# A change to a kernel

A Trainium2 kernel in raw Bass. Each change is traced through the code before it is run; then its result is given, and at the end why.

## The inputs

From the reference program:

~~~python
kernel_name = 'mk_adaln_d1_jaxref_r8_b07b06'
~~~

The reference program's inputs, by name, type and shape:

~~~text
L0_attn_x: float32 [4, 1024, 128]
L0_attn_A_log: float32 [128, 16]
L0_attn_B_param: float32 [128, 16]
L0_attn_C_param: float32 [128, 16]
L0_attn_log_dt: float32 [128]
L0_attn_in_w: float32 [256, 128]
L0_attn_in_b: float32 [256]
L0_attn_out_w: float32 [128, 128]
L0_attn_out_b: float32 [128]
L0_attn_ln_g: float32 [128]
L0_attn_ln_b: float32 [128]
L0_ffn_W_proj: float32 [128, 128]
L0_ffn_b_proj: float32 [128]
L0_ffn_W_gate: float32 [128, 8]
L0_ffn_W1: float32 [8, 128, 512]
L0_ffn_b1: float32 [8, 512]
L0_ffn_ln1_g: float32 [8, 512]
L0_ffn_ln1_b: float32 [8, 512]
L0_ffn_W2: float32 [8, 512, 128]
L0_ffn_b2: float32 [8, 128]
L0_ffn_ln_g: float32 [128]
L0_ffn_ln_b: float32 [128]
L0_c: float32 [4, 128]
L0_wmod: float32 [128, 768]
~~~

## The kernel

This version passes the check below. Parts that the changes do not touch are left out, as marked.

~~~python
import concourse.bass as bass
from concourse import mybir
from contextlib import ExitStack
FP32 = mybir.dt.float32
BF16 = mybir.dt.bfloat16
I32 = mybir.dt.int32
ALU = mybir.AluOpType
ACT = mybir.ActivationFunctionType
AX = mybir.AxisListType
P = 128
B, L, D = 4, 1024, 128
NS = 16
IC = L // P
NT = B * IC
HT = IC // 2
N = B * L
E, H = 8, 512
# ... lines 18 to 20 left out
QD = 32
JQ = P // QD
LN_EPS = 1e-5
LOG_LO = -18.420680743952367
PJ = D + E
# ... lines 26 to 37 left out
class Steps:
    def __init__(self, eng, sem):
        self.eng, self.sem, self.base, self.n = eng, sem, 0, 0
    def mark(self, ins):
        ins.then_inc(self.sem, 1)
        self.n += 1
        return self.now()
    def now(self):
        return self.base + self.n
    def settle(self, upto=None):
        self.eng.wait_ge(self.sem, self.now() if upto is None else upto)
# ... lines 49 to 54 left out
def adaln_program(nc, x, A_log, B_param, C_param, log_dt, in_w, in_b, out_w, out_b, ln_g, ln_b,
                  W_proj, b_proj, W_gate, W1, b1, ln1_g, ln1_b, W2, b2, f_ln_g, f_ln_b, c, wmod, out):
    k_pad = nc.dram_tensor("k_pad", [D, 2 * P], FP32, kind="Internal").ap()
    la_rows = nc.dram_tensor("la_rows", [D, NS], FP32, kind="Internal").ap()
    rows = nc.dram_tensor("rows", [N, 3 * D], FP32, kind="Internal").ap()
    out_rows = out.rearrange("b l d -> (b l) d")
    ctx = ExitStack()
    with ctx:
        def sb(name, shape, dt=FP32):
            return ctx.enter_context(nc.sbuf_tensor(name, shape, dt))
        def sem(name):
            return ctx.enter_context(nc.semaphore(name))
        X = sb("X", [P, B, IC, D])
# ... lines 68 to 70 left out
        BIG = sb("BIG", [P, TRING * 4 * JQ * P])
# ... lines 72 to 78 left out
        KN = BIG[:, 0:NS * P].rearrange("p (n l) -> p n l", n=NS)
        NR = sb("NR", [P, IC, D])
        NTt = sb("NTt", [P, IC, P])
        YT2 = V[:, 0:IC, :]
# ... lines 83 to 95 stand in the diff
        AL = sb("AL", [P, NS])
        BP = sb("BP", [P, NS])
# ... lines 98 to 101 left out
        LA32 = sb("LA32", [P, QD])
        CB32 = sb("CB32", [P, QD])
        LAT = sb("LAT", [P, QD])
        CBT = sb("CBT", [P, QD])
        AQ = sb("AQ", [P, QD])
        KP = sb("KP", [P, 2 * P])
        iota_d = sb("iota_d", [P, P])
        iota_d1 = sb("iota_d1", [P, P])
# ... lines 110 to 120 stand in the diff
        lngc = sb("lngc", [P, 1])
        lnbc = sb("lnbc", [P, 1])
# ... lines 123 to 132 stand in the diff
        part_in = sb("part_in", [3, 2 * D], BF16)
        part_out = sb("part_out", [3, D], BF16)
        part_pb = sb("part_pb", [3, B * PJ], BF16)
        below = sb("below", [3, 2])
# ... lines 137 to 201 left out
        st1 = sb("st1", [P, RING, 2, 6])
        mv1 = sb("mv1", [P, RING, 2, 2])
# ... lines 204 to 225 stand in the diff
        s_lb = sem("log_decay_broadcast")
        s_wst = sem("state_input_weights_ready")
        s_vl = sem("state_output_exponents_ready")
        s_v = sem("state_output_weights_ready")
        s_aq = sem("chunk_decay_ready")
        s_sbz = sem("block_states_zeroed")
# ... lines 232 to 241 stand in the diff
        s_r2e = sem("projection_weights_ready")
        s_gl = sem("final_gates_ready")
# ... lines 244 to 246 left out
        s_vx = sem("input_variances_ready")
        s_rx = sem("input_rstds_ready")
        s_vh = sem("modulated_variances_ready")
        s_rh = sem("modulated_rstds_ready")
        s_nb = sem("norm_shifts_ready")
# ... lines 252 to 297 left out
        s_x1 = sem("x1_ready")
        s_nl = sem("last_x1_rows_normed")
# ... lines 300 to 305 stand in the diff
            at = 2 if q in SPARE_BANK_UNITS else 6
            return PS[:, at:at + 2, :]
        def bc(ap, shape):
            return ap.to_broadcast(shape)
        def row_onehots(c):
            return nc.vector.tensor_tensor(OR[:, OHC * c:OHC * c + OHC], bc(iota_b[:].unsqueeze(1), [P, OHC, P]),
                                     bc(rowb[:, OHC * c:OHC * c + OHC].unsqueeze(2), [P, OHC, P]), ALU.is_equal)
        block = ctx.enter_context(nc.Block())
        @block.sync
        def _(sp):
            with nc.allow_non_contiguous_dma("small vectors"):
                for dst, src in ((AL[:], A_log), (LD[:], log_dt.rearrange("(d a) -> d a", a=1))):
                    sp.dma_start(dst, src).then_inc(s_ssm, 16)
# ... lines 319 to 334 stand in the diff
            sp.dma_start(Wst[:, 0:D * NS],
                         bass.AP(tensor=la_rows.tensor, offset=0, ap=[[0, P], [1, D * NS]])).then_inc(s_lb, 16)
            sp.wait_ge(s_kp, 1)
            sp.dma_start(k_pad, KP[:]).then_inc(s_kd, 16)
            for dst, src in ((gb1[:, 0, :], ln1_g.rearrange("e (k p) -> (e k) p", p=P)),
                             (gb1[:, 1, :], ln1_b.rearrange("e (k p) -> (e k) p", p=P)),
                             (b1n[:], b1.rearrange("e (k p) -> (e k) p", p=P)), (b2n[:], b2)):
                sp.dma_start(dst, src).then_inc(s_e, 16)
            for m, src in enumerate((f_ln_g, f_ln_b)):
                sp.dma_start(lngb[:, m, :], bass.AP(tensor=src.tensor, offset=0, ap=[[0, P], [1, D]])
                             ).then_inc(s_bc, 16)
            def toeplitz(k):
                for j in range(JQ):
                    src = bass.AP(tensor=k_pad.tensor, offset=(QD * j + 4 * k) * 2 * P,
                                  ap=[[1, P], [2 * P, 4], [1, P]])
                    sp.dma_start(T[:, SLOT[k], :, j, :], src).then_inc(s_t[k], 16)
            sp.wait_ge(s_kd, 16)
            for k in INSIDE[:TRING]:
                toeplitz(k)
            for k in range(TRING, 8):
                sp.wait_ge(s_in, k - TRING + 1)
                toeplitz(k)
            sp.wait_ge(s_y, 8)
            sp.dma_start(W1s, W1.rearrange("e d h -> d e h")).then_inc(s_w12, 16)
            sp.dma_start(W2s, W2.rearrange("e (k q) d -> q e k d", q=P)).then_inc(s_w12, 16)
            sp.wait_ge(s_b3, 2)
            for q in range(3):
                sp.dma_start(BR1[q:q + 1].rearrange("p e h -> p (e h)"), b1p[:, q, :]).then_inc(s_br, 16)
                sp.dma_start(BR2[q:q + 1].rearrange("p e d -> p (e d)"), b2p[:, q, :]).then_inc(s_br, 16)
            sp.wait_ge(s_gl, 1)
            for b in range(B):
                sp.dma_start(rows[b * L:(b + 1) * L, 2 * D:3 * D].rearrange("(i p) d -> p i d", p=P),
                             bc(GL[:, b:b + 1, :], [P, IC, D])).then_inc(s_xf, 16)
            for b in range(B):
                for h in range(2):
                    q, i = 2 * b + h, HT * h
                    at = b * L + i * P
                    sp.wait_ge(s_x1b, q + 1)
# ... lines 373 to 376 left out
                sp.wait_ge(s_pje, 2 * b + 2)
                sp.dma_start(rows[b * L:(b + 1) * L, 0:D].rearrange("(i p) d -> p i d", p=P),
                             XF[:, b * IC:(b + 1) * IC, :]).then_inc(s_xf, 16)
            sp.wait_ge(s_pre, 16 * 2 * B)
            for u in range(RING):
                sp.wait_ge(s_sc[u], 16 * (MAX_TILES // RING))
        @block.gpsimd
        def _(pool):
# ... lines 385 to 389 left out
            step.mark(g.memset(ident[:], 0.0))
# ... lines 391 to 393 left out
            count_up(part[:], 1, 0, 0, 1)
            count_up(left[:], 1, P - 1, 0, -1).then_inc(s_iota, 1)
            step.settle()
            g.affine_select(out=ident[:], in_=ident[:], pattern=[[-1, P]], compare_op=ALU.not_equal, fill=1.0,
# ... lines 398 to 403 stand in the diff
            pool.wait_ge(s_la, 2)
            def v_exponents(c):
                n = QD // 4
                g.tensor_tensor(V[:, c * n:c * n + n, :], bc(iota_d1[:].unsqueeze(1), [P, n, P]),
                                bc(LAT[:, c * n:c * n + n].unsqueeze(2), [P, n, P]), ALU.mult).then_inc(s_vl, 1)
            def rstd(w, h, ready, done, count):
                pool.wait_ge(ready, count)
                g.tensor_tensor(rs[:, w, h, :], ve[:, w, h, :], half[:, 0:HT], ALU.pow).then_inc(done, 1)
# ... lines 412 to 449 stand in the diff
            count_up(tiota_b[:], NT, 0, 1, 0)
            count_up(erev[:], E, E, -1, 0)
# ... lines 452 to 459 left out
            g.affine_select(out=lower[:], in_=onesb[:], pattern=[[1, P]], compare_op=ALU.is_gt, fill=0.0,
                            base=0, channel_multiplier=-1).then_inc(s_one, 1)
            pool.wait_ge(s_gl, 1)
            for q in range(2 * B):
# ... lines 464 to 468 left out
                g.tensor_tensor(Hh[:, u, i:i + HT], X[:, u, i:i + HT], bc(GLB[:, u:u + 1, :], [P, HT, D]),
                                ALU.add).then_inc(s_x1b, 1)
            for n, half_t in enumerate(HALVES):
                pool.wait_ge(s_ot, n + 1)
                g.tensor_tensor(OT[:, half_t, 1, :], OT[:, half_t, 0, :],
                                bc(tiota_b[:, half_t].unsqueeze(2), [P, NT // 2, MAX_TILES]),
                                ALU.mult).then_inc(s_ott, 1)
# ... lines 476 to 503 left out
        def _(act):
            a = nc.scalar
            with nc.allow_non_contiguous_dma("c transposed"):
# ... lines 507 to 537 stand in the diff
                q = 2 * b + h
                act.wait_ge(s_nb, before + q + 1)
                if clear:
                    act.wait_ge(turned, q - 1)
                for i in range(HT):
                    last = a.activation(NR[:, HT * h + i, :], tiles(src, b, h)[:, i, :], ACT.Identity,
                                        bias=nb[:, h, i:i + 1], scale=rs[:, 1, h, i:i + 1])
                last.then_inc(s_n, 1)
            def turned(b, h):
                act.wait_ge(s_tp, 2 * b + h + 1)
                a.copy(NTt[:, HT * h:HT * h + HT, :], PS[:, h, :]).then_inc(s_nt, 1)
            def split_uz(b, h):
                act.wait_ge(s_uz, 2 * b + h + 1)
                src = PS[:, 2 + 2 * h:4 + 2 * h, :].rearrange("p k (a c) -> p (k a) c", a=2)
# ... lines 552 to 558 stand in the diff
            split_uz(0, 0)
# ... lines 560 to 568 left out
            act.wait_ge(s_ptr, 2)
            a.copy(gb1T[:].rearrange("p m e k -> p (m e k)"), PS[:, 2, 0:2 * QD]).then_inc(s_etr, 1)
            act.wait_ge(s_vl, 4)
            a.activation(V[:], V[:], ACT.Exp).then_inc(s_v, 1)
# ... lines 573 to 580 left out
            for k in range(8):
# ... lines 582 to 584 left out
                dst = YS[:, k % 2, :, P - 1:P]
                dst = bass.AP(tensor=dst.tensor, offset=dst.offset, ap=[*dst.ap[:-1], [-1, P]])
                a.copy(dst, PS[:, k, :].rearrange("p (g q) -> p g q", g=4)).then_inc(s_ys, 1)
                if k == 1:
                    block_states(1)
            def gated(q):
# ... lines 591 to 594 left out
                a.copy(YT2[:, HT * h:HT * h + HT, :], PS[:, h, :]).then_inc(s_nt2, 1)
            def projected(q):
                act.wait_ge(s_pj, q + 1)
                src = proj_banks(q).rearrange("p k (a c) -> p (k a) c", a=2)
                a.copy(XF[:, HT * q:HT * q + HT, :], src[:, :, 0:D])
                a.copy(LG[:, HT * q:HT * q + HT, :], src[:, :, D:PJ]).then_inc(s_pje, 1)
# ... lines 601 to 618 left out
            for n, half_t in enumerate(HALVES):
                act.wait_ge(s_ot, n + 1)
                a.activation(OT[:, half_t, 2, :], OT[:, half_t, 0, :], ACT.Identity,
                             scale=part[:, 0:1]).then_inc(s_otp, 1)
            def copy_xt(t, u, first):
# ... lines 624 to 626 left out
                a.copy(XT[:, u, :], PS[:, 4, 0:P]).then_inc(s_xt, 1)
            def gelu(t, u, first):
# ... lines 629 to 632 left out
                for k in range(KC):
                    a.activation(AT[:, u, k, :], PS[:, 3, P * k:P * k + P], ACT.Gelu,
                                 bias=gb1T[:, 1, bass.ds(e, 1), k],
                                 scale=gb1T[:, 0, bass.ds(e, 1), k]).then_inc(s_a, 1)
# ... lines 637 to 649 left out
        def _(dve):
            v = nc.vector
            step = Steps(dve, s_dve)
            v.memset(LA32[:], 0.0)
            v.memset(CB32[:], 0.0)
            step.mark(v.memset(KP[:, P:2 * P], 0.0))
# ... lines 656 to 658 left out
            step.settle()
# ... lines 660 to 674 stand in the diff
                c = 4 * w + 2 * h
                v.memset(tick[:, c:c + 1], 0.0)
                for i in range(HT):
                    last = v.bn_stats(st[:, w, h, i, :], src[:, i, :])
                return last
            def row_means(w, h):
                c = 4 * w + 2 * h + 1
                v.memset(tick[:, c:c + 1], 0.0)
                for i in range(HT):
                    last = v.bn_aggr(mv[:, w, h, i, :], st[:, w, h, i, :])
                return last
            def row_vars(w, h):
                return v.tensor_scalar(ve[:, w, h, :], mv[:, w, h, :, 1], LN_EPS, None, ALU.add)
            def shifts(h):
                return v.scalar_tensor_tensor(nb[:, h, :], mv[:, 1, h, :, 0], -1.0, rs[:, 1, h, :],
# ... lines 690 to 715 stand in the diff
                    ins = v.scalar_tensor_tensor(dst[:, i, :], dst[:, i, :], rs[:, 0, h, i:i + 1], sa,
                                                 ALU.mult, ALU.add)
                shifted = step.mark(ins)
# ... lines 719 to 727 stand in the diff
                for m in range(2):
                    step.mark(v.tensor_copy(tmp, row))
                    step.settle()
                    step.mark(v.scalar_tensor_tensor(row, tmp, below[:, m:m + 1], row, ALU.mult, ALU.add))
                    step.settle()
# ... lines 733 to 754 stand in the diff
                modulate(b, 0)
# ... lines 756 to 758 left out
            step.mark(row_means(1, 1))
            step.settle()
# ... lines 761 to 788 stand in the diff
                step.settle()
# ... lines 790 to 803 left out
            three_parts(row_pb[:], part_pb[:], part_pb[:]).then_inc(s_r2e, 1)
            step.mark(v.memset(St[:, 0], 0.0))
            dve.wait_ge(s_aq, 1)
            for c2 in range(2):
# ... lines 808 to 819 left out
                v.tensor_tensor(S, S, bc(CBT[:, half_g].unsqueeze(2).unsqueeze(3), [P, 16, IC, B]),
                                ALU.mult).then_inc(s_st, 1)
# ... lines 822 to 827 left out
            for k in range(8):
                dve.wait_ge(s_yt, k + 1)
                zk = Z[:].rearrange("p i b (j g) -> p g j (i b)", g=QD)[:, 4 * k:4 * k + 4]
                src = PS[:, k, :].rearrange("p (g j m) -> p g j m", g=4, j=JQ)
                for g4 in range(4):
                    last = v.tensor_tensor(zk[:, g4], src[:, g4], zk[:, g4], ALU.mult)
                last.then_inc(s_yz, 1)
            def mixer_step(q, shift_earlier=True):
                b, h = q // 2, q % 2
                dve.wait_ge(s_op, q + 1)
                xb, hb = X[:, b, HT * h:HT * h + HT, :], Hh[:, b, HT * h:HT * h + HT, :]
                ps = PS[:, 2 + h, :].rearrange("p (i d) -> p i d", d=D)
                step.mark(v.tensor_tensor(ps, ps, hb, ALU.add))
# ... lines 841 to 847 stand in the diff
                step.settle()
                v.tensor_tensor(xb, ps, xb, ALU.add).then_inc(s_x1, 1)
# ... lines 850 to 852 left out
                step.mark(row_means(1, h))
                step.settle()
                row_vars(1, h).then_inc(s_vh, 1)
            def normed_here(q):
                h = q % 2
                dve.wait_ge(s_rh, 2 * B + q + 1)
# ... lines 859 to 973 left out
            def expert_step(t, k, rounds=None):
# ... lines 975 to 988 left out
                if not static or 1 <= t <= MAX_TILES:
# ... lines 990 to 992 left out
                    v.tensor_scalar(NH[:, w, :], PS[:, w, :], mv1[:, w, 0, 0:1], rs1[:, w, 0:1],
                                    ALU.subtract, ALU.mult).then_inc(s_nh, 1)
                token = XG[:, (k - RING - 1) % XRING]
                if final:
                    if rounds is not None:
                        dve.wait_ge(s_sc[w], 16 * rounds)
                    v.scalar_tensor_tensor(FO[:, w, :], PS[:, 5 + w, 0:D], mv1[:, w, 1, 0:1], token[:, 2 * D:3 * D],
                                           ALU.subtract, ALU.mult).then_inc(s_fo, 1)
# ... lines 1001 to 1006 left out
                if final:
                    dve.wait_ge(s_rsd1, t)
                    dve.wait_ge(s_fo, t - RING)
                    v.scalar_tensor_tensor(FO[:, w, :], FO[:, w, :], rs1[:, w, 1:2], token[:, D:2 * D],
                                           ALU.mult, ALU.add).then_inc(s_f, 1)
                if stats:
                    step.settle()
                    v.tensor_scalar(ve1[:, u, pairs], mv1[:, u, pairs, 1], LN_EPS, None, ALU.add).then_inc(s_var1, 1)
# ... lines 1015 to 1029 left out
        def _(pe):
            m = nc.tensor
            def fill(bank, rows, n):
# ... lines 1033 to 1069 stand in the diff
                pe.wait_ge(s_nt, q + 1)
                for i in range(HT):
                    dst = PS[:, 2 + 2 * h + i // 2, i % 2 * 256:i % 2 * 256 + 256]
# ... lines 1073 to 1083 stand in the diff
            with nc.tensor.Fori(1, B) as b:
                for h in range(2):
# ... lines 1086 to 1089 left out
            for b in range(B):
                last = m.matmul(pb_product(b), bc(cbsT[:, 0, b:b + 1], [P, 3]), WPG[:], start=True, stop=True)
            last.then_inc(s_r2, 1)
            pe.wait_ge(s_uze, 2 * B - 1)
            m.transpose(PS[:, 2, 0:QD], gb1[:, 0, :], ident[0:QD, 0:QD])
            m.transpose(PS[:, 2, QD:2 * QD], gb1[:, 1, :], ident[0:QD, 0:QD]).then_inc(s_ptr, 1)
            def inside(k):
                pe.wait_ge(s_t[k], 16 * JQ)
                for g in range(4 * k, 4 * k + 4):
                    for j in range(JQ):
                        last = m.matmul(PS[QD * j:QD * j + QD, k, g % 4 * P:g % 4 * P + P], Um[:, :, QD * j + g],
                                 T[:, SLOT[k], g % 4, j, :], start=(g % 4 == 0), stop=False, skip_group_check=True)
# ... lines 1102 to 1108 stand in the diff
                    d = QD * j + g
                    last = m.matmul(PS[QD * j:QD * j + QD, 6 + g // 16, g % 16 * QD:g % 16 * QD + QD],
                                    Wst[:, d * NS:d * NS + QD], Um[:, :, d], start=True, stop=True,
                                    skip_group_check=True)
# ... lines 1113 to 1127 left out
            for k in INSIDE[2:TRING]:
                if k == 2:
                    pe.wait_ge(s_etr, 2)
# ... lines 1131 to 1141 left out
            def gated_turn(q):
                for i in range(HT):
                    last = m.transpose(PS[:, q % 2, P * i:P * i + P], Z[:, HT * (q % 2) + i, q // 2, :], ident[:])
                last.then_inc(s_tp2, 1)
            def gated_out(q):
                h = q % 2
# ... lines 1148 to 1154 stand in the diff
                for i in range(HT):
                    last = m.matmul(PS[:, 2 + h, P * i:P * i + P], YT2[:, HT * h + i, :], outwT[:],
                                    start=False, stop=True, skip_group_check=True)
# ... lines 1158 to 1166 left out
            def project(q):
# ... lines 1168 to 1173 left out
                for k in range(2):
                    m.matmul(proj_banks(q)[:, k, :].rearrange("p (a c) -> p a c", a=2)[:, :, 0:PJ], ones3[:],
                             bc(part_pb[:, b * PJ:b * PJ + PJ].unsqueeze(1), [3, 2, PJ]), start=True, stop=False,
                             skip_group_check=True)
                pe.wait_ge(s_nt3, q + 1)
                for i in range(HT):
                    dst = proj_banks(q)[:, i // 2, i % 2 * 256:i % 2 * 256 + PJ]
                    last = m.matmul(dst, NTt[:, HT * (q % 2) + i, :], WPB[:, b, :], start=False, stop=True,
                                    skip_group_check=True)
                last.then_inc(s_pj, 1)
            def counts(k):
                a, n = RANGES[k]
                if k == 0:
                    pe.wait_ge(s_one, 2)
# ... lines 1188 to 1195 left out
            for q in range(2 * B + LAG + 1):
# ... lines 1197 to 1205 left out
                    project(n - 1)
                if 0 <= n < 2 * B and not early:
# ... lines 1208 to 1214 stand in the diff
            for t in range(NT):
                if t % (NT // 2) == 0:
# ... lines 1217 to 1224 left out
            def rows_in(t, k, rounds):
                pe.wait_ge(s_g[k], 16 * rounds)
                m.transpose(PS[:, 4, 0:P], XG[:, k, 0:D], ident[:]).then_inc(s_xp, 1)
# ... lines 1228 to 1242 left out
            def down(t, u, e, first):
                dst = PS[:, 5 + u, 0:D]
# ... lines 1245 to 1306 left out
~~~

## The check

Each version is built for the chip and then run in the instruction-level simulator with its race detector on. The run must end, and the outputs must be finite and agree with the reference within bounds. A version can fail by a data race, a semaphore race, a deadlock, NaN or inf, wrong values, a read of memory that it has not written, or a refusal by the build. The simulator fills memory that was never written with NaN and refuses most reads of bytes that still belong to an earlier tile.

## Change 1, to the kernel above

~~~diff
--- before.py
+++ after.py
@@ -83,13 +83,15 @@
         YS = sb("YS", [P, 2, 4, P])
         St = sb("St", [P, IC, QD, B])
         Stmp = sb("Stmp", [P, QD, B])
-        MOD = sb("MOD", [P, B, 4, D])
-        GT = YS[:, 0]
+        MOD = sb("MOD", [P, 2, B, D])
+        misc = sb("misc", [P, 2 * B + E])
         GT2 = YS[:, 1]
         GL = sb("GL", [P, B, D])
         GLB = sb("GLB", [P, B, D])
+        GT = GL[:]
         lngb = sb("lngb", [P, 2, D])
         scT = sb("scT", [P, B])
+        ecT = sb("ecT", [P, B])
         cT = sb("cT", [P, B])
         wm = St[:].rearrange("p i g b -> p (i g b)")[:, 0:6 * D].rearrange("p (m d) -> p m d", m=6)
         cbsT = sb("cbsT", [P, 2, B])
@@ -110,11 +112,12 @@
         left = sb("left", [P, 1])
         part = sb("part", [P, 1])
         ident = sb("ident", [P, P])
+        one_row = sb("one_row", [1, 3])
         lower = sb("lower", [P, P], BF16)
         onesb = sb("onesb", [P, P], BF16)
         ones3 = sb("ones3", [3, P], BF16)
-        inw = NR[:, 1:3, :]
-        outw = NR[:, 3, :]
+        inw = YS[:, 0, 0:2, :]
+        outw = YS[:, 0, 2, :]
         wpr = sb("wpr", [P, D])
         wgt = sb("wgt", [P, E])
         bpc = sb("bpc", [P, 1])
@@ -123,10 +126,11 @@
         inwT = sb("inwT", [P, 2 * D])
         inwG = sb("inwG", [P, 2 * D])
         outwT = sb("outwT", [P, D])
-        wprT = NR[:, 0, :]
+        wprT = YS[:, 0, 3, :]
         WPG = sb("WPG", [P, PJ])
         WPB = sb("WPB", [P, B, PJ])
         row_in = sb("row_in", [3, 2 * D])
+        row_low = sb("row_low", [3, 2 * D])
         row_out = sb("row_out", [3, D])
         row_pj = sb("row_pj", [3, PJ])
         row_pb = sb("row_pb", [3, B * PJ])
@@ -204,22 +208,27 @@
         rs1 = sb("rs1", [P, RING, 2])
         ve1 = sb("ve1", [P, RING, 2])
         PS = ctx.enter_context(nc.psum_tensor("PS", [P, 8, 512], FP32))
+        MODP = PS[:, 6:8, :].rearrange("p k (a m d) -> p (k a) m d", a=2, m=2)
         s_x = sem("x_loaded")
         s_ssm = sem("decay_params_loaded")
         s_bcp = sem("coefficients_loaded")
         s_c = sem("c_loaded")
         s_wm = sem("wmod_loaded")
         s_w0 = sem("in_weights_loaded")
+        s_w1 = sem("in_vectors_loaded")
         s_w = sem("mixer_weights_loaded")
         s_e = sem("expert_vectors_loaded")
         s_bc = sem("final_norm_rows_loaded")
         s_iota = sem("iotas_ready")
         s_id = sem("identity_ready")
         s_one = sem("ones_ready")
+        s_ec = sem("exp_c_ready")
         s_silu = sem("silu_c_ready")
         s_ea = sem("decay_exps_ready")
         s_la = sem("log_decay_ready")
         s_ke = sem("kernel_exps_ready")
+        s_cb = sem("kernel_factors_ready")
+        s_bel = sem("part_signs_ready")
         s_kp = sem("kernel_ready")
         s_kd = sem("kernel_in_dram")
         s_ld = sem("log_decay_in_dram")
@@ -232,10 +241,16 @@
         s_t = [sem(f"toeplitz_loaded{k}") for k in range(8)]
         s_ptr = sem("setup_transposed")
         s_etr = sem("setup_transposes_copied")
-        s_mod = sem("modulation_products")
-        s_me = sem("modulation_copied")
+        s_mod = sem("modulation_rows")
+        s_gp = sem("gate_products")
+        s_me = sem("gates_copied")
+        s_iwt = sem("in_weights_transposed")
+        s_iwc = sem("in_weights_copied")
+        s_rp = sem("in_bias_product")
+        s_rc = sem("in_bias_copied")
+        s_msc = sem("small_products_copied")
         s_inw = sem("in_weights_ready")
-        s_r1 = sem("in_bias_product")
+        s_r1 = sem("small_products")
         s_r1e = sem("in_bias_ready")
         s_wge = sem("router_weight_copied")
         s_r2 = sem("projection_bias_products")
@@ -300,6 +315,8 @@
         s_x1b = sem("x1_shifted")
         s_dve = sem("dve_steps")
         s_pool = sem("pool_steps")
+        def mod_row(b, m):
+            return MODP[:, bass.ds(b, 1), m, :].rearrange("p a d -> p (a d)")
         def pb_product(b):
             return PS[0:3, 0, 0:PJ] if b == B - 1 else PS[0:3, 1, 64 + b * PJ:64 + b * PJ + PJ]
         def proj_banks(q):
@@ -319,16 +336,13 @@
                 sp.dma_start(X[:, 0], x[0].rearrange("(i p) d -> p i d", p=P)).then_inc(s_x0, 16)
                 for dst, src in ((BP[:], B_param), (CP[:], C_param)):
                     sp.dma_start(dst, src).then_inc(s_bcp, 16)
-                for b in range(1, B):
-                    sp.dma_start(X[:, b], x[b].rearrange("(i p) d -> p i d", p=P)).then_inc(s_x, 16)
                 for dst, src in ((outw, out_w), (wpr[:], W_proj), (wgt[:], W_gate),
                                  (bpc[:], b_proj.rearrange("(d a) -> d a", a=1)),
-                                 (lngc[:], ln_g.rearrange("(d a) -> d a", a=1)),
-                                 (lnbc[:], ln_b.rearrange("(d a) -> d a", a=1)),
-                                 (row_in[:], bass.AP(tensor=in_b.tensor, offset=0, ap=[[0, 3], [1, 2 * D]])),
                                  (row_out[:], bass.AP(tensor=out_b.tensor, offset=0, ap=[[0, 3], [1, D]])),
                                  (row_pj[:, 0:D], bass.AP(tensor=b_proj.tensor, offset=0, ap=[[0, 3], [1, D]]))):
                     sp.dma_start(dst, src).then_inc(s_w, 16)
+                for b in range(1, B):
+                    sp.dma_start(X[:, b], x[b].rearrange("(i p) d -> p i d", p=P)).then_inc(s_x, 16)
             sp.wait_ge(s_la, 1)
             sp.dma_start(la_rows, LA32[:, 0:NS]).then_inc(s_ld, 16)
             sp.wait_ge(s_ld, 16)
@@ -398,6 +412,7 @@
                             base=0, channel_multiplier=1).then_inc(s_id, 1)
             g.memset(half[:], -0.5)
             g.memset(Wst[:, D * NS:], 0.0)
+            g.memset(one_row[:], 1.0)
             g.memset(ones3[:], 1.0).then_inc(s_one, 1)
             pool.wait_ge(s_iota, 1)
             pool.wait_ge(s_one, 1)
@@ -412,38 +427,54 @@
             def zero_states(q):
                 n = QD // B
                 g.memset(SBk[:, n * q:n * q + n].rearrange("p g j m -> p (g j m)"), 0.0).then_inc(s_sbz, 1)
-            v_exponents(0)
-            rstd(0, 0, s_vx, s_rx, 1)
-            v_exponents(1)
-            v_exponents(2)
-            rstd(0, 1, s_vx, s_rx, 2)
-            v_exponents(3)
-            def norm_step(q, h, clear):
-                if clear:
+            def norm_step(q, h):
+                if q > 2:
                     pool.wait_ge(s_n, q - 2)
                 rstd(1, 1 - h, s_vh, s_rh, q)
                 rstd(0, 1 - h, s_vx, s_rx, q + 2)
-                if q <= 2:
-                    half_n = slice(8 * (q - 1), 8 * q)
-                    step.mark(g.tensor_tensor(KN[:, half_n], KN[:, half_n],
-                                              bc(CB32[:, half_n].unsqueeze(2), [P, 8, P]), ALU.mult))
-                elif q <= 4:
-                    for n in (8,) if q == 3 else (4, 2):
-                        step.settle()
-                        step.mark(g.tensor_tensor(KN[:, 0:n], KN[:, 0:n], KN[:, n:2 * n], ALU.add))
-                    if q == 4:
-                        step.settle()
-                        g.tensor_tensor(KP[:, 0:P], KN[:, 0], KN[:, 1], ALU.add).then_inc(s_kp, 1)
+            def in_bias_parts():
+                pool.wait_ge(s_rc, 1)
+                pool.wait_ge(s_bel, 1)
+                for m in range(2):
+                    step.mark(g.tensor_copy(part_in[:], row_in[:]))
+                    step.settle()
+                    step.mark(g.tensor_tensor(row_low[:], part_in[:], bc(below[:, m:m + 1], [3, 2 * D]), ALU.mult))
+                    step.settle()
+                    step.mark(g.tensor_tensor(row_in[:], row_in[:], row_low[:], ALU.add))
+                    step.settle()
+                g.tensor_copy(part_in[:], row_in[:]).then_inc(s_r1e, 1)
+            def kernel_factors(k):
+                half_n = slice(8 * k, 8 * k + 8)
+                step.mark(g.tensor_tensor(KN[:, half_n], KN[:, half_n],
+                                          bc(CB32[:, half_n].unsqueeze(2), [P, 8, P]), ALU.mult))
+            def kernel_sum(n):
+                step.settle()
+                step.mark(g.tensor_tensor(KN[:, 0:n], KN[:, 0:n], KN[:, n:2 * n], ALU.add))
+            rstd(0, 0, s_vx, s_rx, 1)
+            pool.wait_ge(s_cb, 1)
+            pool.wait_ge(s_ke, 1)
+            kernel_factors(0)
+            rstd(0, 1, s_vx, s_rx, 2)
+            kernel_factors(1)
+            in_bias_parts()
+            kernel_sum(8)
+            norm_step(1, 1)
+            for n in (4, 2):
+                kernel_sum(n)
+            step.settle()
+            g.tensor_tensor(KP[:, 0:P], KN[:, 0], KN[:, 1], ALU.add).then_inc(s_kp, 1)
+            for q in range(2, 2 * B - 1):
+                norm_step(q, q % 2)
+                if q < 6:
+                    v_exponents(q - 2)
                 else:
-                    zero_states(q - 5)
-            pool.wait_ge(s_ke, 1)
-            for q in range(1, 2 * B - 1):
-                norm_step(q, q % 2, q > 2)
+                    zero_states(0)
             pool.wait_ge(s_n, 5)
             rstd(1, 0, s_vh, s_rh, 2 * B - 1)
-            zero_states(2)
+            zero_states(1)
             pool.wait_ge(s_n, 6)
             rstd(1, 1, s_vh, s_rh, 2 * B)
+            zero_states(2)
             zero_states(3)
             count_up(iota_b[:], P, 0, 1, 0)
             count_up(giota_b[:], MAX_TILES, 0, 1, 0)
@@ -507,31 +538,41 @@
                 act.dma_start(cT[:], c.rearrange("b d -> d b")).then_inc(s_c, 16)
             act.dma_start(wm, wmod.rearrange("k (m d) -> k m d", m=6)).then_inc(s_wm, 16)
             act.dma_start(inw, in_w.rearrange("(a p) d -> p a d", p=P)).then_inc(s_w0, 16)
+            with nc.allow_non_contiguous_dma("small vectors"):
+                for dst, src in ((lngc[:], ln_g.rearrange("(d a) -> d a", a=1)),
+                                 (lnbc[:], ln_b.rearrange("(d a) -> d a", a=1)),
+                                 (row_in[0:1], in_b.rearrange("(a e) -> a e", a=1))):
+                    act.dma_start(dst, src).then_inc(s_w1, 16)
             act.wait_ge(s_ssm, 32)
             a.activation(EA[:], AL[:], ACT.Exp)
             a.activation(DT[:], LD[:], ACT.Exp).then_inc(s_ea, 1)
             act.wait_ge(s_c, 16)
-            a.activation(scT[:], cT[:], ACT.Silu).then_inc(s_silu, 1)
-            for b in range(B):
-                act.wait_ge(s_mod, b + 1)
-                for m, one in ((0, 0.0), (1, 1.0), (2, 0.0)):
-                    last = a.activation(MOD[:, b, m, :], PS[:, 2 + b, m * D:m * D + D], ACT.Copy, bias=one)
-                last.then_inc(s_me, 1)
-            act.wait_ge(s_ptr, 1)
-            a.copy(inwT[:], PS[:, 0, 0:2 * D])
-            a.copy(outwT[:], PS[:, 0, 2 * D:3 * D])
-            a.copy(wprT, PS[:, 0, 3 * D:4 * D]).then_inc(s_etr, 1)
+            a.activation(ecT[:], cT[:], ACT.Exp, scale=-1.0).then_inc(s_ec, 1)
             act.wait_ge(s_la, 2)
             act.wait_ge(s_iota, 1)
             for n in range(NS):
                 last = a.activation(KN[:, n], iota_d[:], ACT.Exp, scale=LA32[:, n:n + 1])
             last.then_inc(s_ke, 1)
-            act.wait_ge(s_mod, B + 1)
-            a.copy(MOD[:, :, 3, :], PS[:, 6, :].rearrange("p (b d) -> p b d", b=B)).then_inc(s_me, 1)
             a.activation(AQ[:], LAT[:], ACT.Exp, scale=float(P)).then_inc(s_aq, 1)
+            act.wait_ge(s_iwt, 1)
+            act.wait_ge(s_w1, 48)
+            a.copy(inwT[:], PS[:, 0, 0:2 * D]).then_inc(s_iwc, 1)
+            a.activation(inwG[:], PS[:, 0, 0:2 * D], ACT.Copy, scale=lngc[:, 0:1]).then_inc(s_inw, 1)
+            act.wait_ge(s_ptr, 1)
+            a.copy(outwT[:], PS[:, 5, 0:D])
+            a.copy(wprT, PS[:, 5, D:2 * D]).then_inc(s_etr, 1)
+            act.wait_ge(s_rp, 1)
+            a.copy(row_in[:], PS[0:3, 4, 0:2 * D]).then_inc(s_rc, 1)
             act.wait_ge(s_lb, 16)
             a.activation(Wst[:, 0:D * NS], Wst[:, 0:D * NS], ACT.Exp,
                          scale=left[:, 0:1]).then_inc(s_wst, 1)
+            act.wait_ge(s_gp, 1)
+            for m in range(2):
+                last = a.copy(MOD[:, m].rearrange("p b d -> p (b d)"), PS[:, 2 + m, :])
+            last.then_inc(s_me, 1)
+            act.wait_ge(s_r1, 1)
+            a.copy(misc[:], PS[:, 5, 256:256 + 2 * B + E])
+            a.copy(row_pj[:, D:PJ], PS[0:3, 5, 272:280]).then_inc(s_msc, 1)
             def tiles(buf, b, h):
                 return buf[:, bass.ds(b, 1), HT * h:HT * h + HT, :].rearrange("p a i d -> p (a i) d")
             def normed(src, b, h, before, turned, clear):
@@ -552,7 +593,6 @@
                 a.copy(U[:, HT * h:HT * h + HT, bass.ds(b, 1), :].rearrange("p i a d -> p (i a) d"), src[:, :, 0:D])
                 a.activation(Z[:, HT * h:HT * h + HT, bass.ds(b, 1), :].rearrange("p i a d -> p (i a) d"),
                              src[:, :, D:2 * D], ACT.Silu).then_inc(s_uze, 1)
-            act.wait_ge(s_r1, 1)
             normed(Hh, 0, 0, 0, s_tp, False)
             turned(0, 0)
             normed(Hh, 0, 1, 0, s_tp, False)
@@ -660,15 +700,24 @@
             step.mark(v.tensor_scalar(EA[:], EA[:], DT[:, 0:1], -1.0, ALU.mult, ALU.mult))
             step.settle()
             v.tensor_scalar(LA32[:, 0:NS], EA[:], LOG_LO, 0.0, ALU.max, ALU.min).then_inc(s_la, 1)
+            dve.wait_ge(s_iota, 1)
+            for m in range(2):
+                last = v.tensor_scalar(below[:, m:m + 1], part[0:3], m + 0.5, -1.0, ALU.is_ge, ALU.mult)
+            last.then_inc(s_bel, 1)
+            dve.wait_ge(s_la, 1)
+            v.transpose(LAT[:], LA32[:]).then_inc(s_la, 1)
+            dve.wait_ge(s_ec, 1)
+            step.mark(v.tensor_scalar(ecT[:], ecT[:], 1.0, None, ALU.add))
+            step.settle()
+            step.mark(v.reciprocal(ecT[:], ecT[:]))
+            step.settle()
+            v.tensor_tensor(scT[:], cT[:], ecT[:], ALU.mult).then_inc(s_silu, 1)
             dve.wait_ge(s_bcp, 32)
             step.mark(v.tensor_scalar(CP[:], CP[:], DT[:, 0:1], None, ALU.mult))
             step.settle()
             step.mark(v.tensor_tensor(CB32[:, 0:NS], CP[:], BP[:], ALU.mult))
-            dve.wait_ge(s_la, 1)
-            step.settle()
-            step.mark(v.transpose(CBT[:], CB32[:]))
-            v.transpose(LAT[:], LA32[:]).then_inc(s_la, 1)
-            dve.wait_ge(s_iota, 1)
+            step.settle()
+            v.transpose(CBT[:], CB32[:]).then_inc(s_cb, 1)
             def tiles(buf, b, h):
                 return buf[:, bass.ds(b, 1), HT * h:HT * h + HT, :].rearrange("p a i d -> p (a i) d")
             def row_stats(src, w, h):
@@ -690,26 +739,25 @@
                                               ALU.mult, ALU.mult)
             def modulate(b, h, first=False, last=False):
                 q, o = 2 * b + h, 1 - h
-                before = step.now()
+                if not first:
+                    step.settle()
+                    step.mark(row_means(1, o))
+                    step.settle()
+                    row_vars(1, o).then_inc(s_vh, 1)
                 if not last:
                     sums_x = step.mark(row_stats(tiles(X, b + h, o), 0, o))
-                if not first:
-                    step.settle(before)
-                    means_h = step.mark(row_means(1, o))
-                if first:
-                    dve.wait_ge(s_me, 1)
                 src, dst = tiles(X, b, h), tiles(Hh, b, h)
-                ca1, sa = (MOD[:, bass.ds(b, 1), m, :].rearrange("p a d -> p (a d)") for m in (1, 0))
+                ca1, sa = mod_row(b, 1), mod_row(b, 0)
                 for i in range(HT):
                     ins = v.scalar_tensor_tensor(dst[:, i, :], src[:, i, :], mv[:, 0, h, i, 0:1], ca1,
                                                  ALU.subtract, ALU.mult)
                 scaled = step.mark(ins)
-                if not first:
-                    step.settle(means_h)
-                    row_vars(1, o).then_inc(s_vh, 1)
                 if not last:
                     step.settle(sums_x)
                     means_x = step.mark(row_means(0, o))
+                if not first:
+                    dve.wait_ge(s_rh, q)
+                    shifts(o).then_inc(s_nb, 1)
                 dve.wait_ge(s_rx, q + 1)
                 step.settle(scaled)
                 for i in range(HT):
@@ -719,9 +767,6 @@
                 if not last:
                     step.settle(means_x)
                     row_vars(0, o).then_inc(s_vx, 1)
-                if not first:
-                    dve.wait_ge(s_rh, q)
-                    shifts(o).then_inc(s_nb, 1)
                 step.settle(shifted)
                 step.mark(row_stats(dst, 1, h))
             def three_parts(row, part_row, tmp):
@@ -733,22 +778,13 @@
                 return v.tensor_copy(part_row, row)
             dve.wait_ge(s_x0, 16)
             step.mark(row_stats(tiles(X, 0, 0), 0, 0))
-            for m in range(2):
-                v.tensor_scalar(below[:, m:m + 1], part[0:3], m + 0.5, -1.0, ALU.is_ge, ALU.mult)
             step.settle()
             step.mark(row_means(0, 0))
             step.settle()
             row_vars(0, 0).then_inc(s_vx, 1)
+            dve.wait_ge(s_mod, B)
             modulate(0, 0, first=True)
-            dve.wait_ge(s_w, 144)
-            dve.wait_ge(s_etr, 1)
-            v.tensor_scalar(inwG[:], inwT[:], lngc[:, 0:1], None, ALU.mult).then_inc(s_inw, 1)
-            dve.wait_ge(s_r1, 1)
-            step.mark(v.tensor_tensor(row_in[:], row_in[:], PS[0:3, 7, 0:2 * D], ALU.add))
-            step.settle()
-            three_parts(row_in[:], part_in[:], part_in[:]).then_inc(s_r1e, 1)
             dve.wait_ge(s_x, 16 * (B - 1))
-            dve.wait_ge(s_me, B)
             with nc.vector.Fori(1, B) as b:
                 step.enter(b - 1, 12)
                 modulate(b - 1, 1)
@@ -761,28 +797,28 @@
             row_vars(1, 1).then_inc(s_vh, 1)
             dve.wait_ge(s_rh, 2 * B)
             shifts(1).then_inc(s_nb, 1)
-            step.mark(v.tensor_copy(cbsT[:, 0, :], PS[:, 7, 256:260]))
-            step.mark(v.tensor_scalar(cbsT[:, 1, :], PS[:, 7, 260:264], 1.0, None, ALU.add))
+            dve.wait_ge(s_msc, 1)
+            step.mark(v.tensor_copy(cbsT[:, 0, :], misc[:, 0:B]))
+            step.mark(v.tensor_scalar(cbsT[:, 1, :], misc[:, B:2 * B], 1.0, None, ALU.add))
             step.mark(v.tensor_copy(WPG[:, 0:D], wpr[:]))
-            step.mark(v.tensor_copy(WPG[:, D:PJ], PS[:, 7, 264:272]))
-            step.mark(v.tensor_copy(row_pj[:, D:PJ], PS[0:3, 7, 272:280]))
+            step.mark(v.tensor_copy(WPG[:, D:PJ], misc[:, 2 * B:2 * B + E]))
             step.settle()
             for b in range(B):
                 last = v.tensor_scalar(WPB[:, b, :], WPG[:], cbsT[:, 1, b:b + 1], None, ALU.mult)
             last.then_inc(s_wge, 1)
-            dve.wait_ge(s_me, B + 1)
-            for m in (2, 3):
-                step.mark(v.scalar_tensor_tensor(GT, MOD[:, :, m, :], -1.0, MOD[:, :, m, :], ALU.mult, ALU.max))
-                step.mark(v.tensor_scalar(GT2, MOD[:, :, m, :], 0.0, 2.0, ALU.is_ge, ALU.mult))
+            dve.wait_ge(s_me, 1)
+            for m in range(2):
+                step.mark(v.scalar_tensor_tensor(GT, MOD[:, m], -1.0, MOD[:, m], ALU.mult, ALU.max))
+                step.mark(v.tensor_scalar(GT2, MOD[:, m], 0.0, 2.0, ALU.is_ge, ALU.mult))
                 step.settle()
                 step.mark(v.tensor_scalar(GT2, GT2, -1.0, None, ALU.add))
                 step.mark(v.tensor_scalar(GT, GT, 0.25, None, ALU.max))
                 step.settle()
-                step.mark(v.tensor_tensor(MOD[:, :, m, :], GT, GT2, ALU.mult))
+                step.mark(v.tensor_tensor(MOD[:, m], GT, GT2, ALU.mult))
                 step.settle()
             dve.wait_ge(s_bc, 32)
-            v.tensor_tensor(GL[:], MOD[:, :, 3, :], bc(lngb[:, 0:1, :], [P, B, D]), ALU.mult)
-            v.tensor_tensor(GLB[:], MOD[:, :, 3, :], bc(lngb[:, 1:2, :], [P, B, D]), ALU.mult).then_inc(s_gl, 1)
+            v.tensor_tensor(GL[:], MOD[:, 1], bc(lngb[:, 0:1, :], [P, B, D]), ALU.mult)
+            v.tensor_tensor(GLB[:], MOD[:, 1], bc(lngb[:, 1:2, :], [P, B, D]), ALU.mult).then_inc(s_gl, 1)
             dve.wait_ge(s_e, 64)
             for nat, rest, parts in ((b1n, b1r, b1p), (b2n, b2r, b2p)):
                 step.mark(v.tensor_copy(parts[:, 0, :], nat[:]))
@@ -841,7 +877,7 @@
                 step.settle()
                 step.mark(v.tensor_scalar(ps, ps, 10.0, -10.0, ALU.min, ALU.max))
                 step.settle()
-                step.mark(v.tensor_tensor(ps, ps, bc(MOD[:, b, 2:3, :], [P, HT, D]), ALU.mult))
+                step.mark(v.tensor_tensor(ps, ps, bc(MOD[:, 0, b:b + 1, :], [P, HT, D]), ALU.mult))
                 if q:
                     dve.wait_ge(s_rh, 2 * B + q)
                     shifts(1 - h).then_inc(s_nb, 1)
@@ -1033,37 +1069,45 @@
                 for _ in range(n):
                     m.matmul(PS[:, bank, :], ident[:], rows, start=True, stop=True)
             pe.wait_ge(s_id, 1)
-            pe.wait_ge(s_w0, 16)
-            m.transpose(PS[:, 0, 0:D], inw[:, 0, :], ident[:])
-            m.transpose(PS[:, 0, D:2 * D], inw[:, 1, :], ident[:])
+            pe.wait_ge(s_one, 1)
             pe.wait_ge(s_silu, 1)
             pe.wait_ge(s_wm, 16)
             wmf = wm.rearrange("p m d -> p (m d)")
             for b in range(B):
-                m.matmul(PS[:, 2 + b, 0:3 * D], bc(scT[:, b:b + 1], [P, P]), wmf[:, 0:3 * D],
-                         start=True, stop=True).then_inc(s_mod, 1)
-            for b in range(B):
-                last = m.matmul(PS[:, 6, b * D:b * D + D], bc(scT[:, b:b + 1], [P, P]), wm[:, 5, :],
-                                start=True, stop=True)
-            last.then_inc(s_mod, 1)
-            pe.wait_ge(s_w, 144)
-            m.transpose(PS[:, 0, 2 * D:3 * D], outw, ident[:])
-            m.transpose(PS[:, 0, 3 * D:4 * D], wpr[:], ident[:]).then_inc(s_ptr, 1)
+                m.matmul(MODP[:, b].rearrange("p m d -> p (m d)"), bc(scT[:, b:b + 1], [P, P]), wmf[:, 0:2 * D],
+                         start=True, stop=False, skip_group_check=True)
+                m.matmul(MODP[:, b, 1, :], ones3[0:1, :], ones3[0:1, :], start=False, stop=True,
+                         skip_group_check=True).then_inc(s_mod, 1)
+            pe.wait_ge(s_w0, 16)
+            m.transpose(PS[:, 0, 0:D], inw[:, 0, :], ident[:])
+            m.transpose(PS[:, 0, D:2 * D], inw[:, 1, :], ident[:]).then_inc(s_iwt, 1)
+            for k, col in enumerate((2, 5)):
+                for b in range(B):
+                    last = m.matmul(PS[:, 2 + k, b * D:b * D + D], bc(scT[:, b:b + 1], [P, P]), wm[:, col, :],
+                                    start=True, stop=True)
+            last.then_inc(s_gp, 1)
+            pe.wait_ge(s_w, 96)
+            m.transpose(PS[:, 5, 0:D], outw, ident[:])
+            m.transpose(PS[:, 5, D:2 * D], wpr[:], ident[:]).then_inc(s_ptr, 1)
+            pe.wait_ge(s_iwc, 1)
+            pe.wait_ge(s_w1, 48)
+            m.matmul(PS[0:3, 4, 0:2 * D], bc(lnbc[:], [P, 3]), inwT[:], start=True, stop=False, skip_group_check=True)
+            m.matmul(PS[0:3, 4, 0:2 * D], one_row[:], row_in[0:1, :], start=False, stop=True,
+                     skip_group_check=True).then_inc(s_rp, 1)
             pe.wait_ge(s_etr, 1)
-            m.matmul(PS[0:3, 7, 0:2 * D], bc(lnbc[:], [P, 3]), inwT[:], start=True, stop=True)
-            m.matmul(PS[:, 7, 256:260], wm[:, 3, :], scT[:], start=True, stop=True)
-            m.matmul(PS[:, 7, 260:264], wm[:, 4, :], scT[:], start=True, stop=True)
-            m.matmul(PS[:, 7, 264:272], wprT, wgt[:], start=True, stop=True)
-            m.matmul(PS[0:3, 7, 272:280], bc(bpc[:], [P, 3]), wgt[:], start=True, stop=True).then_inc(s_r1, 1)
+            m.matmul(PS[:, 5, 256:260], wm[:, 3, :], scT[:], start=True, stop=True)
+            m.matmul(PS[:, 5, 260:264], wm[:, 4, :], scT[:], start=True, stop=True)
+            m.matmul(PS[:, 5, 264:272], wprT, wgt[:], start=True, stop=True)
+            m.matmul(PS[0:3, 5, 272:280], bc(bpc[:], [P, 3]), wgt[:], start=True, stop=True).then_inc(s_r1, 1)
             def rows_turn(h, q):
                 pe.wait_ge(s_n, q + 1)
                 for i in range(HT):
                     last = m.transpose(PS[:, h, P * i:P * i + P], NR[:, HT * h + i, :], ident[:])
                 last.then_inc(s_tp, 1)
-                fill(6, X[:, 0, 0:HT].rearrange("p i d -> p (i d)"), 1)
             def in_products(h, q, clear):
                 if clear:
                     pe.wait_ge(s_uze, q - 1)
+                fill(2 + 2 * h, X[:, 0, 0:HT].rearrange("p i d -> p (i d)"), 1)
                 for k in range(2):
                     m.matmul(PS[:, 2 + 2 * h + k, :].rearrange("p (a c) -> p a c", a=2), ones3[:],
                              bc(part_in[:].unsqueeze(1), [3, 2, 2 * D]), start=True, stop=False, skip_group_check=True)
@@ -1073,11 +1117,11 @@
                     last = m.matmul(dst, NTt[:, HT * h + i, :], inwG[:], start=False, stop=True, skip_group_check=True)
                 last.then_inc(s_uz, 1)
             pe.wait_ge(s_x0, 16)
-            fill(1, X[:, 0, 0:HT].rearrange("p i d -> p (i d)"), 11)
-            pe.wait_ge(s_me, B)
+            fill(1, X[:, 0, 0:HT].rearrange("p i d -> p (i d)"), 6)
+            pe.wait_ge(s_me, 1)
+            pe.wait_ge(s_msc, 1)
             pe.wait_ge(s_inw, 1)
             pe.wait_ge(s_r1e, 1)
-            pe.wait_ge(s_one, 1)
             for h in range(2):
                 rows_turn(h, h)
                 in_products(h, h, False)
@@ -1102,7 +1146,6 @@
                 last.then_inc(s_in, 1)
             pe.wait_ge(s_uze, 2 * B)
             pe.wait_ge(s_wst, 1)
-            pe.wait_ge(s_me, B + 1)
             Um = U[:].rearrange("p i b d -> p (i b) d")
             for g in range(QD):
                 for j in range(JQ):
@@ -1148,7 +1191,7 @@
                 if q >= 2:
                     pe.wait_ge(s_x1, q - 1)
                 if q <= LAG:
-                    fill(6, MOD[:, 0].rearrange("p m d -> p (m d)"), 1)
+                    fill(6, MOD[:, 0].rearrange("p b d -> p (b d)"), 1)
                 m.matmul(PS[:, 2 + h, :].rearrange("p (i d) -> p i d", i=HT), ones3[:],
                          bc(part_out[:].unsqueeze(1), [3, HT, D]), start=True, stop=False, skip_group_check=True)
                 pe.wait_ge(s_nt2, q + 1)
@@ -1208,7 +1251,7 @@
                     rows_turn2(n)
                 if n == 2 * B - 1:
                     counts(0)
-            spare = MOD[:, 0].rearrange("p m d -> p (m d)")
+            spare = MOD[:, 0].rearrange("p b d -> p (b d)")
             fill(4, spare, 2)
             counts(1)
             fill(4, spare, 8)
~~~

### Trace

1. The diff, in order.
- Buffers: MOD becomes [P,2,B,D]; `misc`, `ecT`, `one_row` and `row_low` are added. GT moves to GL, and inw/outw/wprT move from NR to YS[:,0]. MODP views banks 6 and 7.
- Semaphores: s_w1, s_ec, s_cb, s_bel, s_gp, s_iwt, s_iwc, s_rp, s_rc, s_msc are added.
- SP: X[1..3] loads go later; three vector loads move to the ACT queue; s_w totals 96.
- Pool: kernel factors and in-bias parts move ahead of the norm steps, v_exponents and zero_states go later.
- ACT: silu becomes Exp; new copies appear from banks 0, 2, 3, 4, 5.
- DVE: silu is finished, modulate is reordered and reads PSUM rows, misc replaces bank 7 reads, gates are re-indexed.
- PE: setup products are rearranged, fills move from bank 6 to 2+2h.

2. Are the modulation rows right? For each b, one fp32 matmul with `start=True` writes 256 columns of MODP[:, b]; then `ones3[0:1, :]` against itself, K=1, adds 1 on columns m=1 with `start=False`. The Trainium skill's PSUM page says a first_mm clears written bits for the whole bank, on the quadrants the matmul writes, but keeps data. Going b=0, b=1 in bank 6, b=0 is already complete when b=1 clears bits, and the m=1 columns of b=1 have their bits set before the add. Columns m=0 never see a stop, but both matmuls carry skip_group_check and last_mm has no hardware effect. So mod_row(b,0) is shift, mod_row(b,1) is 1+scale, as MOD held before.

3. Does anything touch banks 6/7 while DVE reads them? DVE waits `s_mod, B` = 4, the number of increments. rows_turn no longer fills 6. The next writer is the Wst product loop after `pe.wait_ge(s_uze, 2 * B)`: s_uze 8 needs s_nb 8, issued after the last modulate. Ordered. Each scalar_tensor_tensor has one PSUM tensor input (in1), legal.

4. Silu: ACT waits s_c and writes exp(-c) to ecT. DVE waits s_ec, adds 1, settles, takes the reciprocal, settles, multiplies by cT, increments s_silu. cT arrival follows through s_ec. The value is c/(1+exp(-c)).

5. Setup chain, as a possible cycle. PE: s_id, s_one 1, s_silu, s_wm, then s_mod x4; s_w0, s_iwt; s_gp; s_w 96 (six DMAs x 16), s_ptr; wait s_iwc and s_w1 48, s_rp; wait s_etr, s_r1. ACT: s_iwt and s_w1, s_iwc, s_inw; wait s_ptr, s_etr; wait s_rp, s_rc; s_lb; s_gp, s_me; s_r1, s_msc. Every wait meets an earlier producer; SP issues the Wst load before waiting s_kp, so s_lb does not depend on Pool's sum. No cycle.

6. Bank use in setup. Bank 0 is read by ACT for inwT and inwG; PE returns to it only at rows_turn(0), behind s_inw. Bank 5 is read after s_ptr and rewritten after s_etr; columns 256:280 are read after s_r1. Banks 2 and 3 are read before s_me, bank 4 before s_rc. PE waits s_me, s_msc, s_inw and s_r1e before in_products. The moved fill sits after the `s_uze, q - 1` wait in the loop, and bank 2+2h was last read by unit q-2, whose count is q-1. Clean.

7. In-bias: row_in[0:1] is loaded (s_w1), `one_row` [1,3] replicates it over three rows while lnbc times inwT accumulates. one_row is set by Pool before the ones3 memset whose increment PE waits for. ACT then overwrites row_in after s_rp. Pool waits s_rc and s_bel; for m=0 and 1 it copies, settles, multiplies by below (0 or -1), settles, adds, settles; the final copy raises s_r1e. It gives the same three parts.

8. Modulate: marks per call in the loop are row_means(1), sums_x, scaled, means_x, shifted, row_stats = 6; two calls give 12, matching `step.enter(b - 1, 12)`. The opening settle covers the preceding row_stats; row_means is settled before row_vars.

9. Pool against DVE. First trip: s_vx 1 gives s_rx 1; modulate(0,0) gives s_vx 2, s_rx 2. q=1: DVE raises s_vh 1 at the start, Pool norm_step(1) gives s_rh 1, DVE shifts, then has s_rx 2, then raises s_vx 3, which Pool awaits second. Middle q=4: Pool waits s_n 2, which of DVE's loop work needs only earlier shifts. Last q=7: Pool waits s_n 5, s_vh 7. nb[:, o] and rs[:,1,o] are rewritten at q only after s_n q-2, exactly the earlier ACT reader of that half. s_rx reaches 8 at norm_step(6). No hang and no overwrite.

10. Do moved Pool jobs stay complete? v_exponents(0..3) run at q=2..5, so s_vl reaches 4; zero_states 0,1,2,3 run once each. kernel_factors(0),(1) are marked and each kernel_sum settles first: 8, 4, 2, then KP. CB32 is settled before the CBT transpose raises s_cb. CBT itself is unmarked, yet DVE later settles on later DVE increments, and ACT/DVE are strict FIFO in the skill.

11. Lost waits. DVE dropped `s_w, 144`; it reads wpr, row_pj and row_out after s_msc, which follows s_r1 and so PE's s_w 96. DVE's St memset follows s_msc, after the last wm read. X[1..3] still has s_x 48 before the loop.

12. Aliases. YS[:,0] holds inw, outw, wprT, last read before s_r1; ACT rewrites YS after that in its own stream. GT in GL is last read by the settled MOD product before GL is overwritten. Gates: column 2 to MOD[:,0], column 5 to MOD[:,1]; mixer uses `MOD[:, 0, b:b + 1, :]`, GL uses MOD[:,1]. misc 0:4, 4:8, 8:16 match bank 5 columns 256:272. MOD[:,0] is still 512 wide for fills. SBUF shrinks by nearly 3 KiB.

13. Operand legality: inwG uses Copy with a [P,1] scale, a form ScalarE takes; Pool touches only SBUF; the K=1 matmuls start at partition 0. The riskiest new access is DVE reading MODP across the dynamic loop, closed by s_mod 4 before it and s_uze 8 after. Nothing found fails; the forecast is a pass, with residual doubt in left-out lines.

Verdict before the run: it passes the check (chance of passing: 84 in 100).

### Result

The version passed the check. It also gave the right result on a Trainium2 chip.

## Why change 1 passed

A near version failed with a data race:

~~~text
PsumBankConflict: PSUM bank conflict (core 0): Activation READ(PS) and the earlier PE WRITE(PS) both use PSUM bank 4, partitions 0-31, and nothing orders them: the earlier instruction is PE instruction #26 and engine Activation is only synchronized with PE instructions through #22.
Prior Instruction I-2994 :  PE Matmult out=[dt.float32@PS_set+2320:[[4096, 3], [1, 8]]] in=[dt.float32@wgt_set:[[8, 128], [1, 8]], dt.float32@bpc_set:[[1, 128], [0, 3]]] start_tensor_calc=True stop_tensor_calc=True tile_size=(128, 32) tile_position=(0, 0)  update:S[small_products]++1
[cut]
~~~

From that version to this one:

~~~diff
--- before.py
+++ after.py
@@ -86,8 +86,8 @@
         MOD = sb("MOD", [P, 2, B, D])
         misc = sb("misc", [P, 2 * B + E])
-        GT = NTt[:, 0:B, :]
         GT2 = YS[:, 1]
         GL = sb("GL", [P, B, D])
         GLB = sb("GLB", [P, B, D])
+        GT = GL[:]
         lngb = sb("lngb", [P, 2, D])
         scT = sb("scT", [P, B])
@@ -572,6 +572,6 @@
             last.then_inc(s_me, 1)
             act.wait_ge(s_r1, 1)
-            a.copy(misc[:], PS[:, 4, 256:256 + 2 * B + E])
-            a.copy(row_pj[:, D:PJ], PS[0:3, 4, 272:280]).then_inc(s_msc, 1)
+            a.copy(misc[:], PS[:, 5, 256:256 + 2 * B + E])
+            a.copy(row_pj[:, D:PJ], PS[0:3, 5, 272:280]).then_inc(s_msc, 1)
             def tiles(buf, b, h):
                 return buf[:, bass.ds(b, 1), HT * h:HT * h + HT, :].rearrange("p a i d -> p (a i) d")
@@ -1096,8 +1096,8 @@
                      skip_group_check=True).then_inc(s_rp, 1)
             pe.wait_ge(s_etr, 1)
-            m.matmul(PS[:, 4, 256:260], wm[:, 3, :], scT[:], start=True, stop=True)
-            m.matmul(PS[:, 4, 260:264], wm[:, 4, :], scT[:], start=True, stop=True)
-            m.matmul(PS[:, 4, 264:272], wprT, wgt[:], start=True, stop=True)
-            m.matmul(PS[0:3, 4, 272:280], bc(bpc[:], [P, 3]), wgt[:], start=True, stop=True).then_inc(s_r1, 1)
+            m.matmul(PS[:, 5, 256:260], wm[:, 3, :], scT[:], start=True, stop=True)
+            m.matmul(PS[:, 5, 260:264], wm[:, 4, :], scT[:], start=True, stop=True)
+            m.matmul(PS[:, 5, 264:272], wprT, wgt[:], start=True, stop=True)
+            m.matmul(PS[0:3, 5, 272:280], bc(bpc[:], [P, 3]), wgt[:], start=True, stop=True).then_inc(s_r1, 1)
             def rows_turn(h, q):
                 pe.wait_ge(s_n, q + 1)
~~~

The delicate place is the reuse of a PSUM bank that ScalarE still reads during setup. PE runs `pe.wait_ge(s_etr, 1)` and then writes four small products. Here they go to bank 5. ACT's only earlier reads of that bank are the copies to `outwT` and `wprT`, and the second carries `.then_inc(s_etr, 1)`. ScalarE's queue is strict FIFO, so the wait covers both.

The near version wrote the same products to bank 4. ACT reads that bank in `a.copy(row_in[:], PS[0:3, 4, 0:2 * D]).then_inc(s_rc, 1)`, which comes after the `s_etr` increment, and PE never waits for `s_rc` before the products.

Counting PE instructions up to the `s_rp` matmul gives 8 + 2 + 8 + 2 + 2 = 22, and the four products are 23 to 26. This fits "only synchronized with PE instructions through #22" and "#26". The part of the message shown does not print the ACT instruction, but the `row_in` copy is the bank 4 read that waits only for `s_rp`, raised by #22; the `misc` and `row_pj` copies wait for `s_r1`, raised by #26. Columns 272:280 do not overlap columns 0:256. The PSUM skill page's rule decides: two engines must be ordered per bank and quadrant, not per address.

The move of `GT` off `NTt` is separate; a DVE write there against PE's reads in `in_products` is a possible second race, not run.

The trace in hindsight. The forecast was right. Step 6 decided it: "Bank 5 is read after s_ptr and rewritten after s_etr" is the ordering that the near version lacked in bank 4. Step 12 covers the other differing line, `GT` in GL. Recounted: `s_w` 6 x 16 = 96, 12 marks per loop trip, `s_rx` 8 at `norm_step(6)`, and SBUF smaller by nearly 3 KiB. Step 3 on banks 6 and 7, and step 11 on `row_out`, rest partly on left-out lines; step 10 leans on distance for CBT. The result found no race in these on the run, and the chip gave the right values.

To carry over. When setup products are moved to another PSUM bank, list every other engine's access to that bank and quadrant that has to come before the write, and check that the writer's wait covers, directly or through another engine's wait, an increment on the last such access or on a later compute instruction or explicit drain of its engine, even when the columns are disjoint.
